# A change to a kernel

A Trainium2 kernel in raw Bass. Each change is traced through the code before it is run; then its result is given, and at the end why.

## The inputs

From the reference program:

~~~python
kernel_name = 'mk_audio_tower_d2_tok_aud1d256_r4_503f62'
~~~

The reference program's inputs, by name, type and shape:

~~~text
x: float32 [64, 8192]
L0_tok_w1: float32 [16, 2, 3]
L0_tok_b1: float32 [16]
L0_tok_g1: float32 [16]
L0_tok_be1: float32 [16]
L0_tok_m1: float32 [16]
L0_tok_v1: float32 [16]
L0_tok_w2: float32 [64, 16, 3]
L0_tok_b2: float32 [64]
L0_tok_g2: float32 [64]
L0_tok_be2: float32 [64]
L0_tok_m2: float32 [64]
L0_tok_v2: float32 [64]
L0_tok_wq: float32 [8, 64]
L0_tok_bq: float32 [8]
L0_tok_wk: float32 [8, 64]
L0_tok_bk: float32 [8]
L0_tok_wv: float32 [64, 64]
L0_tok_bv: float32 [64]
L0_tok_gamma: float32 []
L0_tok_w3: float32 [128, 64, 4]
L0_tok_b3: float32 [128]
L0_tok_g3: float32 [128]
L0_tok_be3: float32 [128]
L0_tok_m3: float32 [128]
L0_tok_v3: float32 [128]
L0_attn_qkv_weight: float32 [192, 64]
L0_attn_qkv_bias: float32 [192]
L0_attn_proj_weight: float32 [64, 64]
L0_attn_proj_bias: float32 [64]
L0_attn_bias_table: float32 [255, 8]
L0_ffn_W_fx: float32 [64, 512]
L0_ffn_b_fx: float32 [512]
L0_ffn_W_x: float32 [64, 512]
L0_ffn_b_x: float32 [512]
L0_ffn_W_slice: float32 [64, 64]
L0_ffn_b_slice: float32 [64]
L0_ffn_W_q: float32 [64, 64]
L0_ffn_W_k: float32 [64, 64]
L0_ffn_W_v: float32 [64, 64]
L0_ffn_W_out: float32 [512, 64]
L0_ffn_b_out: float32 [64]
L0_ffn_temperature: float32 [1, 8, 1, 1]
L1_attn_ln_g: float32 [64]
L1_attn_ln_b: float32 [64]
L1_attn_fwd_w_ih: float32 [192, 64]
L1_attn_fwd_w_hh: float32 [192, 64]
L1_attn_fwd_b_ih: float32 [192]
L1_attn_fwd_b_hh: float32 [192]
L1_attn_rev_w_ih: float32 [192, 64]
L1_attn_rev_w_hh: float32 [192, 64]
L1_attn_rev_b_ih: float32 [192]
L1_attn_rev_b_hh: float32 [192]
L1_attn_gate_w: float32 [64, 128]
L1_attn_gate_b: float32 [64]
L1_attn_out_w: float32 [64, 64]
L1_attn_out_b: float32 [64]
L1_ffn_Wg: float32 [64, 8]
L1_ffn_bg: float32 [8]
L1_ffn_bias: float32 [8]
L1_ffn_W1: float32 [8, 64, 128]
L1_ffn_b1: float32 [8, 128]
L1_ffn_W2: float32 [8, 128, 64]
L1_ffn_b2: float32 [8, 64]
~~~

## The kernel

This version passes the check below. Parts that the changes do not touch are left out, as marked.

~~~python
import numpy as np
import concourse.bass as bass
from concourse import mybir
F32 = mybir.dt.float32
U32 = mybir.dt.uint32
ALU = mybir.AluOpType
ACT = mybir.ActivationFunctionType
X = mybir.AxisListType.X
EPS = 1e-5
B, L, C = 64, 128, 64
NP = B // 2
HEADS, HD = 8, 8
G = 64
E = 8
LEN = 4096
# ... lines 16 to 27 left out
AT, WIDTH = {}, 0
for _n, _w in PARTS:
    AT[_n] = (WIDTH, _w)
# ... lines 31 to 38 left out
def build(nc, xp, consts, out):
    def sb(name, shape, dt=F32):
        return nc.alloc_sbuf_tensor(name, shape, dt)
    def sem(name):
        return nc.alloc_semaphore(name)
    cst = sb("cst", [128, HOME_WIDTH])
    def c(name, a=0, b=None):
        o, w = ON[name]
        return cst[:, o + a:o + (w if b is None else b)]
    eye = c("eye")
    h = sb("h", [128, B, C])
    xc = sb("xc", [128, B, C])
    big1 = sb("big1", [128, 2 * LEN])
    big2 = sb("big2", [128, 2 * LEN])
    pt = [nc.alloc_psum_tensor(f"bank{l}", [128, 4 * 512], F32) for l in range(2)]
    def T(l, k, n=1):
        return pt[l][:, 512 * k:512 * (k + n)]
# ... lines 56 to 59 left out
    half_neg, eps = sb("half_neg", [128, 1]), sb("eps", [128, 1])
    spare = sb("spare", [128, 32])
    one, one_set = sb("one", [128, 1]), sem("one_set")
# ... lines 63 to 66 left out
    conv_loaded, loaded = sem("conv_consts_loaded"), sem("consts_loaded")
    x_loaded = [sem("x_loaded0"), sem("x_loaded1")]
    bn_var, bn_rs, bn_scale, bn_shift = sem("bn_var"), sem("bn_rsqrt"), sem("bn_scale"), sem("bn_shift")
    w_scaled, pads_zero = sem("conv_weights_scaled"), sem("pads_zero")
    c1_sum, c1_max, h1_ready = sem("conv1_sum"), sem("conv1_max"), sem("h1_ready")
    c2_sum, c2_max, h2_ready = sem("conv2_sum"), sem("conv2_max"), sem("h2_ready")
    stored = sem("out_stored")
    b_copy, b_proj, b_q, b_k, b_v = (sem("1b_" + n) for n in ("h2_copied", "projected", "q_ready", "k_ready", "v_ready"))
    b_energy, b_max, b_exp, b_rs, b_norm = (sem("1b_" + n) for n in ("energy", "max", "exp", "rsum", "normed"))
    b_pT, b_pTc, b_att, b_h3, b_c3, b_h = (sem("1b_" + n) for n in ("pT", "pT_copied", "attended", "h3_ready", "conv3", "h_written"))
    gbv_ready = sem("gamma_bv_ready")
    gbv = sb("gbv", [128, 1])
    def big2_bufs(at, cols, n=2):
# ... lines 80 to 85 left out
    JA = 8
# ... lines 87 to 92 left out
    def stage1a_pe(pe):
        def conv1(ii, k):
            j, w, g = ii * 4 + k, k // 2, k % 2
            if g == 0:
                pe.wait_ge(x_loaded[w], ii * 48 + 48)
# ... lines 98 to 103 left out
        def turn(ii, k):
# ... lines 105 to 108 left out
            else:
                pe.wait_ge(c1_max, JA * 4 + 2)
# ... lines 111 to 121 left out
    def stage1a_dve(v):
# ... lines 123 to 129 left out
        def turn(i, g):
            if g == 0:
                max1(i, 1)
                if isinstance(i, int) and i == JA // 2 - 1:
                    v.wait_ge(loaded, 16)
                    setup3_rows_dve(v)
                    nc.vector.tensor_scalar(a_bqs[:, :], c("a_bq"), -HD ** -0.5, None, ALU.mult).then_inc(a_setup, 1)
                    nc.vector.tensor_scalar(c("a_bias"), c("a_bias"), -1.0, None, ALU.mult).then_inc(a_setup, 1)
# ... lines 138 to 150 left out
        nc.vector.tensor_tensor(bn_s[:, 16:80], bn_s[:, 16:80], c("bn_g", 16, 80), ALU.mult).then_inc(bn_scale, 1)
        v.wait_ge(bn_scale, 4)
        w2v = c("w2").rearrange("p (a c) -> p a c", c=64)
        nc.vector.tensor_tensor(w2v, w2v, bn_s[:, 16:80].unsqueeze(1).to_broadcast([128, 2, 64]), ALU.mult).then_inc(w_scaled, 1)
        turns(v, 2, turn)
    def stage1a_act(act):
        def relu1(i, g):
            act.wait_ge(c1_max, i * 8 + (g * 4 + 6))
            for p in range(4):
                raw, to, bias = h1raw[g][32 * p:32 * (p + 1), :], taps[:, 4 * g + p, :], bn_t[32 * p:32 * (p + 1), 0:1]
                nc.scalar.activation(to[0:32, 1:512], raw[:, 0:511], ACT.Relu, bias=bias)
                nc.scalar.activation(to[32:64, :], raw, ACT.Relu, bias=bias)
                nc.scalar.activation(to[64:96, 0:511], raw[:, 1:512], ACT.Relu, bias=bias).then_inc(h1_ready, 1)
        def turn(i, g):
# ... lines 165 to 169 left out
            nc.scalar.activation(h2all[:, bass.ds(i * 8 + 4 * g, 4), :], h2raw[g].rearrange("p (r n) -> p r n", r=4),
                                 ACT.Relu, bias=bn_t[:, 1:2]).then_inc(h2_ready, 1)
# ... lines 172 to 175 left out
    NG = NP // 4
    rowsum, rowsq, rstd = sb("rowsum", [128, B]), sb("rowsq", [128, B]), sb("rstd", [128, B])
    eps_var = sb("eps_var", [128, B])
    squares = [sb(f"squares{k}", [128, 16 * C]) for k in range(2)]
    ln_sum, ln_cent, ln_sq, ln_var, ln_eps, ln_rstd = (sem("ln_" + n) for n in ("sum", "centred", "squared", "var", "eps", "rstd"))
    LN = [0, NG, NG + NP // 2, NG + NP, NG + NP + B // 8]
    def part(t, first, n):
        return t[:, bass.ds(first, n)]
    def centre(v, num, first, n, src):
        nc.vector.tensor_reduce(part(rowsum, first, n), part(src, first, n), X, ALU.add).then_inc(ln_sum, 1)
        v.wait_ge(ln_sum, num)
        nc.vector.scalar_tensor_tensor(part(xc, first, n), part(rowsum, first, n).unsqueeze(2).to_broadcast([128, n, C]), -1.0 / C,
                                       part(src, first, n), ALU.mult, ALU.add).then_inc(ln_cent, 1)
    def square(act, num, first, n, parity):
        act.wait_ge(ln_cent, num)
        act.wait_ge(ln_var, num)
        nc.scalar.activation(squares[parity][:, 0:C * n].rearrange("p (b c) -> p b c", c=C), part(xc, first, n), ACT.Square,
                             scale=C ** -0.5).then_inc(ln_sq, 1)
    def variance(v, num, first, n, parity):
        v.wait_ge(ln_sq, num)
        nc.vector.tensor_reduce(part(rowsq, first, n), squares[parity][:, 0:C * n].rearrange("p (b c) -> p b c", c=C), X, ALU.add).then_inc(ln_var, 1)
    def rsqrt(pool, num, first, n):
        pool.wait_ge(ln_var, num + 2)
        nc.gpsimd.tensor_tensor(part(eps_var, first, n), part(rowsq, first, n), eps[:, 0:1].to_broadcast([128, n]), ALU.add).then_inc(ln_eps, 1)
        pool.wait_ge(ln_eps, num)
        nc.gpsimd.tensor_tensor(part(rstd, first, n), part(eps_var, first, n), half_neg[:, 0:1].to_broadcast([128, n]), ALU.pow).then_inc(ln_rstd, 1)
    def stage1b_pool(pool):
        pool.wait_ge(h2_ready, JA + 2)
# ... lines 204 to 209 left out
    def rstd_of(first, n):
        return rstd[:, bass.ds(first, n)].unsqueeze(2).to_broadcast([128, n, C])
# ... lines 212 to 228 left out
    def stage1b_pe(pe):
        def slot(i, t):
            ig, tg, _ = back8(i, t, 7)
            if there(ig, N1):
                g, part, par = ig * 2 + (tg // 4 + 1), tg % 4, tg // 4
# ... lines 234 to 277 left out
    def stage1b_dve(v):
        def copy(i, t, first=False):
# ... lines 280 to 318 left out
        v.wait_ge(h2_ready, JA + 2)
        for k in range(2):
            nc.vector.memset(h3g[k], 0.0).then_inc(pads_zero, 1)
        copy(0, 0, first=True)
        v.wait_ge(pads_zero, 4)
        pipelined1(v, slot)
    def stage1b_act(act):
        def slot(i, t):
            ig, tg, _ = back8(i, t, 10)
            if tg % 4 == 0 and there(ig, N1):
                act.wait_ge(b_c3, ig * 2 + (tg // 4 + 1))
                nc.scalar.activation(h[:, bass.ds(ig * 16 + 2 * tg, 8), :].rearrange("p (r s) c -> p s r c", s=2),
                                     bank(7).rearrange("p (s r c) -> p s r c", s=2, r=4), ACT.Identity,
                                     bias=bn_t[:, 2:3], scale=bn_s[:, 82:83]).then_inc(b_h, 1)
# ... lines 333 to 340 left out
            if there(ij, N1):
                act.wait_ge(b_max, n)
                for k in range(2):
                    m = nc.scalar.activation(bP[tj % 2][:, 128 * k:128 * (k + 1)], bank(3 + tj % 2)[:, 128 * k:128 * (k + 1)], ACT.Exp,
                                             bias=bmx[tj % 2][:, k:k + 1], accum_out=bsum[tj % 2][:, k:k + 1])
# ... lines 346 to 364 left out
    (a_xs_r, a_t_r, a_xT_r, a_qkv_r, a_q_r, a_v_r, a_k_r, a_kz_r, a_sc_r, a_mx_r, a_e_r, a_rs_r, a_n_r, a_pt_r, a_ptd_r, a_pta_r,
     a_av_r, a_oT_r, a_pr_r, a_h_r) = (sem("2_" + n) for n in (
         "rows", "rowsT", "rowsT_copied", "qkv", "q_ready", "v_ready", "k_ready", "k_spread", "scores", "max", "exp", "rsum", "normed",
         "pT", "pT_copied_by_vector", "pT_copied_by_scalar", "attended", "heads_outT", "projected", "h_written"))
    m_loaded, LOADED7 = sem("more_consts_loaded"), 21 * 16
    a_setup, a_pb_ps, a_pb_r, a_ones = sem("2_constants"), sem("2_pb_product"), sem("2_pb"), sem("2_ones")
    N2 = NP // 2
    def back(i, t, d):
        return (i, t - d) if t >= d else (i - 1, t - d + 8)
    def exists(i, d, last=N2 - 1):
# ... lines 375 to 389 left out
    def stage2_pool(pool):
        def rows(i, l, first=False):
            n = i * 2 + (l + 1)
            hp = h[:, bass.ds(i * 4 + 2 * l, 2), :]
# ... lines 394 to 396 left out
            nc.gpsimd.tensor_tensor(xs[l].rearrange("p (b c) -> p b c", c=C), xc[:, bass.ds(i * 4 + 2 * l, 2), :],
                                    rstd_of(i * 4 + 2 * l, 2), ALU.mult).then_inc(a_xs_r, 1)
        def spread(i, l):
# ... lines 400 to 402 left out
            nc.gpsimd.tensor_tensor(a_kz[l].rearrange("p (h k) -> p h k", h=4), a_k[l].unsqueeze(1).to_broadcast([128, 4, 128]),
                                    a_m4[:, :].unsqueeze(2).to_broadcast([128, 4, 128]), ALU.mult).then_inc(a_kz_r, 1)
        def normed(i, t):
            pool.wait_ge(a_rs_r, i * 8 + (t + 1))
            P = a_P[t % 4].rearrange("p (j k) -> p j k", j=4)
            nc.gpsimd.tensor_tensor(P, P, a_rs[t % 4].unsqueeze(2).to_broadcast([128, 4, 128]), ALU.mult).then_inc(a_n_r, 1)
        def finish(i):
            rsqrt(pool, i + (LN[1] + 1), i * 4, 4)
        def slot(i, t):
# ... lines 412 to 421 left out
            if isinstance(i, int) and i == N2:
                if t == 0:
                    pool.wait_ge(ln_rstd, LN[1] + 1)
                    pool.wait_ge(a_t_r, NP)
# ... lines 426 to 436 left out
    def stage2_pe(pe):
        def rows(i, l):
# ... lines 439 to 441 left out
            nc.tensor.transpose(bank(2)[:, 0:128], xs[l], eye).then_inc(a_t_r, 1)
# ... lines 443 to 462 left out
        def bias(t):
            nc.tensor.matmul(scores_bank(t), eye, c("a_bias", 512, 1024), start=False, stop=True).then_inc(a_sc_r, 1)
# ... lines 465 to 526 left out
    def stage2_act(act):
# ... lines 528 to 530 left out
        def queries(i, l):
            act.wait_ge(a_qkv_r, i * 2 + (l + 1))
            nc.scalar.activation(a_q[l], bank(2)[:, 128:256], ACT.Identity, bias=a_bqs[:, 0:1], scale=-HD ** -0.5).then_inc(a_q_r, 1)
# ... lines 534 to 575 left out
    def stage2_dve(v):
# ... lines 577 to 579 left out
        def slot(i, t):
# ... lines 581 to 606 left out
            if u == 0 and exists(i, -1, N2 - 1):
                v.wait_ge(a_pr_r, i * 2 + (l - 1))
                hp = h[:, bass.ds(i * 4 + (2 * l - 4), 2), :]
                nc.vector.tensor_tensor(hp, hp, bank(3)[:, 128:256].rearrange("p (b c) -> p b c", c=C), ALU.add).then_inc(a_h_r, 1)
# ... lines 611 to 629 left out
    f_still, f_zero = sem("3_ones_and_zeros"), sem("3_weights_zeroed")
    f_dve, f_pe = sem("3_setup_vector"), sem("3_setup_products")
    (f_xs_r, f_xs1_r, f_t_r, f_xT_r, f_lg_r, f_mx_r, f_sub_r, f_exp_r, f_sum_r, f_rs_r, f_w_r, f_wt_r, f_s_r, f_wT_r, f_nr_r, f_nr2_r,
     f_tk_r, f_tt_r, f_tT_r, f_u_r, f_uc_r, f_vw_r, f_vwc_r, f_l_r, f_lmx_r, f_ls_r, f_e_r, f_et_r, f_ET_r, f_zp_r, f_er_r, f_Z_r,
     f_ot_r, f_h_r) = (sem("3_" + n) for n in (
# ... lines 635 to 638 left out
    f_go = sem("3_operands_seen")
# ... lines 640 to 648 left out
    def setup3_rows_dve(v):
# ... lines 650 to 652 left out
        for raw, b, to, at in (("f_fxT", "f_bfxT", fFT, 0), ("f_xT", "f_bxT", fXT, 8)):
            part = fsum[:, at:at + 8]
# ... lines 655 to 658 left out
    def setup3_middle_dve(v):
# ... lines 660 to 665 left out
        step(nc.vector.scalar_tensor_tensor(bs, c("f_bslice")[0:64].unsqueeze(1).to_broadcast([64, 8, 64]), 1.0 / C,
                                            heads(T(0, 2)[0:64, :]), ALU.mult, ALU.add))
        step(nc.vector.tensor_tensor(bs, bs, fti[0:64, :].unsqueeze(2).to_broadcast([64, 8, 64]), ALU.mult))
        bs = heads(fX[64:128, 512:1024])
        step(nc.vector.scalar_tensor_tensor(bs, c("f_bslice")[64:128].unsqueeze(1).to_broadcast([64, 8, 64]), 1.0 / C,
                                            heads(T(0, 3)[64:128, :]), ALU.mult, ALU.add))
        step(nc.vector.tensor_tensor(bs, bs, fti[64:128, :].unsqueeze(2).to_broadcast([64, 8, 64]), ALU.mult))
    def setup3_mixed_dve(v):
# ... lines 674 to 676 left out
        step(nc.vector.tensor_scalar(f_bd[:, :], eye, c("f_bout"), float(C), ALU.mult, ALU.mult))
    def setup3_last_dve(v):
        step = setup3_step(v, [16])
        v.wait_ge(f_pe, 3)
        for s in range(2):
            r = slice(64 * s, 64 * s + 64)
            step(nc.vector.tensor_scalar(fA[r, 512 * s:512 * (s + 1)], T(0, 0)[r, :], 64.0 ** -0.5, None, ALU.mult))
# ... lines 684 to 711 left out
    def pipelined3(engine, slot):
# ... lines 713 to 716 left out
        with engine.Fori(2, N2 - 1) as i:
            for l in range(2):
                slot(i, l)
        for i in (N2 - 1, N2, N2 + 1):
# ... lines 721 to 727 left out
    def stage3_pool(pool, start=None):
        def rows(i, l, n, first=False):
            hp = h[:, bass.ds(i * 4 + 2 * l, 2), :]
            nc.gpsimd.tensor_tensor(hp, hp, f_bo[:, :].rearrange("p (b c) -> p b c", b=2), ALU.add)
            if not first:
                pool.wait_ge(f_t_r, n - 2)
            nc.gpsimd.tensor_tensor(xs[l].rearrange("p (b c) -> p b c", c=C), xc[:, bass.ds(i * 4 + 2 * l, 2), :],
                                    rstd_of(i * 4 + 2 * l, 2), ALU.mult).then_inc(f_xs_r, 1)
        def rows_plus_1(i, l, n):
            pool.wait_ge(f_xs_r, n)
            pool.wait_ge(f_s_r, n)
            nc.gpsimd.tensor_tensor(f_xs1[l].rearrange("p (s c) -> p s c", s=2)[:, :, 0:64], xs[l].rearrange("p (s c) -> p s c", s=2),
                                    one[:, 0:1].unsqueeze(1).to_broadcast([128, 2, 64]), ALU.add).then_inc(f_xs1_r, 1)
        def weights(i, l, n):
            pool.wait_ge(f_rs_r, n)
            for s in range(2):
                w = f_w[l][:, 512 * s:512 * (s + 1)].rearrange("p (h g) -> p h g", g=64)
# ... lines 745 to 771 stand in the diff
            pool.sem_inc(r_go, 1)
            nc.gpsimd.tensor_tensor(hp, hp, c("g_bout").rearrange("p (b c) -> p b c", b=4), ALU.add).then_inc(r_bias, 1)
        def slot(i, l):
            a, b = job(i, l, 1), job(i, l, 2)
            if exists(b[0], 0):
                pool.wait_ge(f_xs1_r, b[2] - 2)
                rows(*b)
            if exists(a[0], 0):
# ... lines 780 to 790 stand in the diff
                rows(0, l, l + 1, first=True)
            rows_plus_1(0, 0, 1)
        elif start == 1:
            weights(0, 0, 1)
        else:
            pipelined3(pool, slot)
    def stage3_pe(pe, start=None):
        def rows(i, l, n):
            bank = T(0, 0) if isinstance(n, int) and n == 1 else T(1, 3)
            pe.wait_ge(f_xs_r, n)
            nc.tensor.transpose(bank[:, 128:256], xs[l], eye).then_inc(f_t_r, 1)
        def logits(i, l, n):
# ... lines 803 to 816 left out
        def weightsT(i, l, n):
            if l or exists(i, -1):
                pe.wait_ge(f_ls_r, n - 1)
            for k in range(8):
                m = nc.tensor.transpose(T(1, k // 4)[:, 128 * (k % 4):128 * (k % 4) + 128], f_w[l][:, 128 * k:128 * k + 128], eye)
                if k % 4 == 3:
                    m.then_inc(f_wt_r, 1)
        def tokensT(i, l, n):
# ... lines 825 to 827 left out
            for k in range(4):
                m = nc.tensor.transpose(T(1, 2)[:, 128 * k:128 * k + 128], f_tk[l][:, 128 * k:128 * k + 128], eye)
            m.then_inc(f_tt_r, 1)
        def mixed(i, l, n):
            pe.wait_ge(f_tT_r, n)
            pe.sem_inc(f_go, 1)
# ... lines 834 to 838 left out
        def values(i, l, n, more):
            if more:
                pe.wait_ge(f_sub_r, n + 1)
                pe.sem_inc(f_go, 1)
# ... lines 843 to 848 left out
        def pairs(i, l, n):
            pe.wait_ge(f_wT_r, n * 2)
            pe.wait_ge(f_uc_r, n)
            pe.sem_inc(f_go, 1)
# ... lines 853 to 857 left out
        def pairsT(i, l, n):
# ... lines 859 to 861 left out
            for k in range(4):
                m = nc.tensor.transpose(T(1, 3)[:, 128 * k:128 * k + 128], f_le[l][:, 128 * k:128 * k + 128], eye)
            m.then_inc(f_et_r, 1)
        def attended(i, l, n):
            pe.wait_ge(f_vwc_r, n)
            pe.wait_ge(f_ET_r, n)
            pe.sem_inc(f_go, 1)
            for s, h, j, p, q, r in PARTS3:
                rows = slice(64 * r, 64 * r + 64)
                o, at = 128 * (2 * s + q) + 64 * p, 72 * (4 * s + 2 * q + p)
                m = nc.tensor.matmul(regions()[64 * p:64 * p + 64, r, 2 * s + q, 0:65], f_ET[l][rows, o:o + 64], f_vw[l][rows, at:at + 65],
# ... lines 873 to 914 left out
    def stage3_act(act, start=None):
        def rowsT(i, l, n):
            bank = T(0, 0) if isinstance(n, int) and n == 1 else T(1, 3)
            act.wait_ge(f_t_r, n)
            nc.scalar.activation(xT[l], bank[:, 128:256], ACT.Identity, bias=one[:, 0:1]).then_inc(f_xT_r, 1)
# ... lines 920 to 925 left out
        def slot(i, l):
# ... lines 927 to 947 left out
            if not l and exists(i, -2):
                square(act, i + (LN[2] - 1), i * 4 - 8, 4, 0)
# ... lines 950 to 956 left out
    def stage3_dve(v, start=None):
        def shifted(i, l, n):
# ... lines 959 to 962 left out
            nc.vector.tensor_tensor(f_w[l].rearrange("p (h g) -> p h g", g=64), lg, f_mx[l].unsqueeze(2).to_broadcast([128, 16, 64]),
# ... lines 964 to 970 left out
        def tokens(i, l, n):
# ... lines 972 to 977 left out
            nc.vector.tensor_tensor(f_tk[l].rearrange("p (j s c) -> p s j c", j=4, s=2), regions()[:, :, :, 0:64],
                                    nr.unsqueeze(3).to_broadcast([128, 2, 4, 64]), ALU.mult).then_inc(f_tk_r, 1)
        def pairs_shifted(i, l, n):
# ... lines 981 to 985 left out
            nc.vector.tensor_tensor(f_le[l].rearrange("p (s j k) -> p s j k", s=2, k=64), pairs,
                                    mx.unsqueeze(3).to_broadcast([128, 2, 4, 64]), ALU.subtract).then_inc(f_ls_r, 1)
        def attended_scaled(i, l, n):
# ... lines 989 to 992 left out
            nc.vector.tensor_tensor(f_Z[l].rearrange("p (x b c) -> p b x c", b=2, c=64), regions()[:, :, :, 0:64],
                                    zr.unsqueeze(3).to_broadcast([128, 2, 4, 64]), ALU.mult).then_inc(f_Z_r, 1)
        def slot(i, l):
# ... lines 996 to 1000 left out
            if exists(xi, 0):
                v.wait_ge(f_ot_r, x)
                hp = h[:, bass.ds(xi * 4 + 2 * xl, 2), :]
                nc.vector.tensor_tensor(hp, hp, T(1, 3)[:, 0:128].rearrange("p (b c) -> p b c", c=C), ALU.add).then_inc(f_h_r, 1)
# ... lines 1005 to 1008 left out
                rrsum(*a)
            if exists(y[0], 0):
                attended_scaled(*y)
            if not l and exists(i, -2):
                variance(v, i + (LN[2] - 1), i * 4 - 8, 4, 0)
            if l and exists(i, -1):
                v.wait_ge(f_h_r, i * 2 + 2)
                centre(v, i + LN[2], i * 4 - 4, 4, h)
        if start == 0:
            shifted(0, 0, 1)
        elif start == 1:
            rsum(0, 0, 1)
# ... lines 1021 to 1069 stand in the diff
        [sb(f"g_{n}{u}", [128, B]) for u in range(2)] for n in ("set", "r", "z", "omz", "t", "t2", "n", "a", "b", "h"))
    (g_setup, g_rp, g_hp, g_zp, g_rr, g_zr, g_tr, g_t2r, g_nr, g_ar, g_br, g_hr, g_yr) = (sem("5_" + n) for n in (
# ... lines 1072 to 1080 stand in the diff
                                 start=start, stop=True, skip_group_check=True)
        return m
    def gru_pe(pe):
        def steps(i, last):
            for st in range(UN):
                u, group, col = st % 2, st // GS, B * (st % GS)
                n = i * UN + st
                R, Z = (T(group, k)[:, col:col + B] for k in range(2))
                HN = T(u, 3)[:, 0:B]
                pe.wait_ge(g_br, n + 1)
                gru_products(R, 0, g_b[1 - u], False)
                gru_products(HN, 2, g_b[1 - u], True)
                pe.wait_ge(g_ar, n + 1)
                gru_products(R, 0, g_a[1 - u], False).then_inc(g_rp, 1)
                gru_products(HN, 2, g_a[1 - u], False).then_inc(g_hp, 1)
                pe.wait_ge(g_hr, n + 1)
                gru_products(Z, 1, g_hs[1 - u], False).then_inc(g_zp, 1)
                more = st % GS < 6 and not (last and group == 1)
                if more:
                    gru_x(st % GS // 2, st % 2, 1 - group, i * UN + GS * (group + 1))
                nc.tensor.matmul(T(1 - u, 3)[:, 128:384 if more else 512], c("g_hh", 0, 128), c("m_w1", 0, 256 if more else 384),
                                 start=True, stop=True, skip_group_check=True)
        for gate in range(3):
            for half in range(2):
                gru_x(gate, half, 0, 0)
        with pe.Fori(0, L // UN - 1) as i:
            steps(i, False)
        steps(L // UN - 1, True)
    def gru_act(act):
        with act.Fori(0, L // UN) as i:
            for st in range(UN):
                u, n = st % 2, i * UN + (st + 1)
                group, col = st // GS, B * (st % GS)
                act.wait_ge(g_rp, n)
                nc.scalar.activation(g_r[u][:, :], T(group, 0)[:, col:col + B], ACT.Sigmoid, bias=g_bias[:, 0:1]).then_inc(g_rr, 1)
                act.wait_ge(g_zp, n)
                nc.scalar.activation(g_z[u][:, :], T(group, 1)[:, col:col + B], ACT.Sigmoid, bias=g_bias[:, 1:2])
                nc.scalar.activation(g_omz[u][:, :], T(group, 1)[:, col:col + B], ACT.Sigmoid, bias=g_nbz[:, 0:1], scale=-1.0).then_inc(g_zr, 1)
                act.wait_ge(g_t2r, n)
                nc.scalar.activation(g_n[u][:, :], g_t2[u][:, :], ACT.Tanh, bias=c("g_bih", 2, 3)).then_inc(g_nr, 1)
    def gru_dve(v):
        with v.Fori(0, L // UN) as i:
            for st in range(UN):
                u, n = st % 2, i * UN + (st + 1)
                group, col = st // GS, B * (st % GS)
                v.wait_ge(g_hp, n)
                v.wait_ge(g_rr, n)
                nc.vector.scalar_tensor_tensor(g_t[u][:, :], T(u, 3)[:, 0:B], c("g_bhh", 2, 3), g_r[u][:, :], ALU.add, ALU.mult).then_inc(g_tr, 1)
                v.wait_ge(g_tr, n)
                nc.vector.tensor_tensor(g_t2[u][:, :], T(group, 2)[:, col:col + B], g_t[u][:, :], ALU.add).then_inc(g_t2r, 1)
                v.wait_ge(g_zr, n)
                v.wait_ge(g_hr, n)
                v.wait_ge(g_yr, n)
                nc.vector.tensor_tensor(g_b[u][:, :], g_z[u][:, :], g_hs[1 - u][:, :], ALU.mult).then_inc(g_br, 1)
                v.wait_ge(g_nr, n)
                nc.vector.tensor_tensor(g_a[u][:, :], g_omz[u][:, :], g_n[u][:, :], ALU.mult).then_inc(g_ar, 1)
                v.wait_ge(g_ar, n + 1)
                nc.vector.tensor_tensor(g_hs[u][:, :], g_a[u][:, :], g_b[u][:, :], ALU.add).then_inc(g_hr, 1)
    def gru_pool(pool):
        with pool.Fori(0, L // UN) as i:
            for st in range(UN):
                u = st % 2
# ... lines 1143 to 1149 stand in the diff
    o_p, o_g, o_c, o_r, o_o, o_h = (sem("6_" + n) for n in ("products", "gate", "gated", "reverse", "projected", "h_written"))
    gate_diff = cst[:, ON["g_gate"][0]:ON["g_gate"][0] + 128]
    N6 = NJ4 // 4
    def pipelined6(engine, slot):
        for q in range(4):
            slot(0, q)
        with engine.Fori(1, N6 - 1) as i:
            for q in range(4):
                slot(i, q)
        for q in range(4):
            slot(N6 - 1, q)
        for q in range(2):
            slot(N6, q)
    def stage6_pe(pe):
        def products(i, q):
            nc.tensor.matmul(T(q // 2, q % 2), gate_diff, ys[:, :, bass.ds(i * 16 + 4 * q, 4)].rearrange("p t b -> p b t"),
                             start=True, stop=True).then_inc(o_p, 1)
        def slot(i, q):
# ... lines 1168 to 1171 left out
            if there(i, N6):
                n, l = i * 4 + (q + 1), q % 2
                pe.wait_ge(o_h, n)
                pe.wait_ge(o_r, n)
                pe.wait_ge(o_c, n + 2)
                for b in range(4):
                    m = nc.tensor.matmul(T(l, 2)[:, 64 * b:64 * b + 64], cb[l][:, 128 * b:128 * b + 128], c("g_out"), start=True, stop=True)
                m.then_inc(o_o, 1)
# ... lines 1180 to 1188 left out
    def stage6_act(act):
        def slot(i, q):
            if there(i, N6):
                n, l = i * 4 + (q + 1), q % 2
                act.wait_ge(o_p, n)
                act.wait_ge(o_c, n)
                nc.scalar.activation(gg[l], T(q // 2, q % 2)[0:64, :], ACT.Sigmoid, bias=c("g_bgate")[0:64]).then_inc(o_g, 1)
                act.wait_ge(o_o, n)
                nc.scalar.activation(cb[l][64:128, :].rearrange("p (b t) -> p b t", b=4),
                                     ys[64:128, :, bass.ds(i * 16 + 4 * q, 4)].rearrange("p t b -> p b t"), ACT.Identity).then_inc(o_r, 1)
            if q == 1 and there(i if not isinstance(i, int) else i - 1, N6):
                square(act, i * 2 + LN[3], i * 16 - 8, 8, 1)
            if q == 3 and there(i, N6):
                square(act, i * 2 + (LN[3] + 1), i * 16, 8, 0)
# ... lines 1203 to 1209 left out
    def stage6_dve(v):
        def slot(i, q):
            before = there(i if not isinstance(i, int) else i - 1, N6)
            if there(i, N6):
                n, l = i * 4 + (q + 1), q % 2
                v.wait_ge(o_o, n)
                v.wait_ge(o_g, n)
                nc.vector.tensor_tensor(cb[l][0:64, :], T(q // 2, q % 2)[64:128, :], gg[l], ALU.mult).then_inc(o_c, 1)
            if (q and there(i, N6)) or (q == 0 and before):
                v.wait_ge(o_o, i * 4 + (q + 2))
                hp = h[:, bass.ds(i * 16 + (4 * q - 4), 4), :]
                nc.vector.tensor_tensor(hp, hp, T((q + 1) % 2, 2)[:, 0:256].rearrange("p (b c) -> p b c", c=C), ALU.add).then_inc(o_h, 1)
            if q == 0 and before:
                v.wait_ge(o_h, i * 4 + 2)
                centre(v, i * 2 + LN[3], i * 16 - 8, 8, h)
            if q == 2 and there(i, N6):
                v.wait_ge(o_h, i * 4 + 4)
                centre(v, i * 2 + (LN[3] + 1), i * 16, 8, h)
            if q == 1 and before:
                variance(v, i * 2 + LN[3], i * 16 - 8, 8, 1)
            if q == 3 and there(i, N6):
                variance(v, i * 2 + (LN[3] + 1), i * 16, 8, 0)
            if isinstance(i, int) and i == N6 - 1 and q == 1:
                first = [0]
# ... lines 1234 to 1248 left out
    (m_xs_r, m_t_r, m_xT_r, m_lg_r, m_d_r, m_wt_r, m_cw_r, m_ct_r, m_cT_r, m_step, m_hp, m_ra, m_yp, m_y_r, m_acc_r, m_hacc_r,
     m_b2_r, m_hb_r, m_h_r) = (
        sem("7_" + n) for n in ("rows", "rowsT", "rowsT_copied", "gate_logits", "top_diff", "top_weights", "combine", "combineT",
                                "combineT_copied", "gate_steps", "hidden", "relu", "expert_out", "expert_weighted", "experts_added",
                                "h_experts_added", "bias2", "h_bias_added", "h_written"))
    m_setup_ps, m_setup = sem("7_centred_products"), sem("7_centred")
    m_made = sem("7_bias_tables")
    mean_of = sb("mean_of", [128, 128])
    STEPS7 = 23
    def setup7_pe(pe):
        pe.wait_ge(m_made, MADE7)
        pe.wait_ge(m_setup, 3)
# ... lines 1261 to 1265 left out
    def setup7_dve(v):
        v.wait_ge(m_setup_ps, 1)
        for k in range(2):
            nc.vector.tensor_copy(c("m_w1", 512 * k, 512 * (k + 1)), T(0, 1 + k)).then_inc(m_setup, 1)
        nc.vector.tensor_copy(c("m_g"), T(0, 3)[:, 0:16]).then_inc(m_setup, 1)
# ... lines 1271 to 1282 left out
    def stage7_pool(pool, start=False):
        def rows(J, l):
            if not isinstance(J, int) or J >= 2:
                pool.wait_ge(m_t_r, J - 1)
            nc.gpsimd.tensor_tensor(m_xs[l].rearrange("p (b c) -> p b c", c=C), xc[:, bass.ds(J * 8, 8), :],
                                    rstd_of(J * 8, 8), ALU.mult).then_inc(m_xs_r, 1)
        def job(J, l):
# ... lines 1290 to 1300 left out
            hp = h[:, bass.ds(J * 8, 8), :]
            nc.gpsimd.tensor_tensor(hp, hp, m_acc[l].rearrange("p (b c) -> p b c", c=C), ALU.add).then_inc(m_hacc_r, 1)
# ... lines 1303 to 1323 left out
    def combineT7_pe(pe, J, l, bank):
        pe.wait_ge(m_cw_r, J + 1)
        nc.tensor.matmul(bank[0:64, 128:256], m_cw[l], eye, start=True, stop=True).then_inc(m_ct_r, 1)
    def rowsT7_act(act, J, l, bank):
# ... lines 1328 to 1330 left out
        nc.scalar.activation(m_xT[l], bank, ACT.Identity, bias=one[:, 0:1]).then_inc(m_xT_r, 1)
# ... lines 1332 to 1341 left out
    def first7_pe(k):
# ... lines 1343 to 1345 left out
        elif k == 1:
            pe.wait_ge(m_setup, 6)
# ... lines 1348 to 1358 left out
    def stage7_pe(pe):
        def first(J, l, g):
# ... lines 1361 to 1402 left out
        pe.wait_ge(o_h, NJ4 + 2)
# ... lines 1404 to 1460 left out
    def stage7_dve(v):
        def weighted(J, l, e):
# ... lines 1463 to 1473 left out
            w = m_cw[l].rearrange("p (b e) -> p b e", e=8)[:, :, e:e + 1].to_broadcast([128, 8, 64])
            nc.vector.tensor_tensor(m_ye[e % 4].rearrange("p (b c) -> p b c", c=C), out_bank(e).rearrange("p (b c) -> p b c", c=C), w,
                                    ALU.mult).then_inc(m_y_r, 1)
        def bias(J):
            v.wait_ge(m_b2_r, J + 1)
            hp = h[:, bass.ds(J * 8, 8), :]
            nc.vector.tensor_tensor(hp, hp, T(1, 3).rearrange("p (b c) -> p b c", c=C), ALU.add).then_inc(m_hb_r, 1)
        def last(J, l):
            v.wait_ge(m_y_r, J * 8 + 8)
            v.wait_ge(m_hacc_r, J + 1)
            hp = h[:, bass.ds(J * 8, 8), :]
            nc.vector.tensor_tensor(hp, hp, m_ye[3].rearrange("p (b c) -> p b c", c=C), ALU.add).then_inc(m_h_r, 1)
        def job(J, l):
# ... lines 1487 to 1490 left out
            if not isinstance(J, int) or J:
                last(J - 1, 1 - l)
# ... lines 1493 to 1496 left out
            bias(J)
# ... lines 1498 to 1504 left out
        last(NJ7 - 1, 1)
    m_bg, m_bg_r = sb("m_bgs", [128, 64]), sem("7_gate_bias")
    def experts7_load(sp):
        def at(name, a, n):
            o = AT[name][0] + a
            return slice(o, o + n)
        sp.wait_ge(m_made, 2)
        o = AT["a_p"][0]
        for k in range(8):
            sp.dma_start(a_pp[32 * (k % 4):32 * (k % 4) + 8, 64 * (k // 4):64 * (k // 4) + 64],
                         consts[8 * k:8 * k + 8, o:o + 64]).then_inc(m_loaded, 16)
        for name, n in (("iota", 8), ("m_b1", 8), ("m_w2", 512)):
            sp.dma_start(c(name), consts[:, at(name, 0, n)]).then_inc(m_loaded, 16)
        for s in range(2):
            r = slice(64 * s, 64 * s + 64)
            sp.dma_start(c("m_w1")[r], consts[r, at("m_w1", 1024 * s, 1024)]).then_inc(m_loaded, 16)
        for b in range(8):
            sp.dma_start(c("m_b2", 64 * b, 64 * b + 64)[8 * b:8 * b + 8],
                         consts[0:1, at("m_b2", 0, 512)].rearrange("p (e c) -> (p e) c", e=8)).then_inc(m_loaded, 16)
    def setup7_pool(pool):
        pool.wait_ge(loaded, 16)
        pool.wait_ge(m_loaded, LOADED7)
        for k in range(2):
            nc.gpsimd.tensor_tensor(c("m_bd", 512 * k, 512 * k + 512).rearrange("p (e h) -> p e h", e=4),
                                    eye.unsqueeze(1).to_broadcast([128, 4, 128]),
                                    c("m_b1", 4 * k, 4 * k + 4).unsqueeze(2).to_broadcast([128, 4, 128]), ALU.mult).then_inc(m_made, 1)
    def setup7_centre_dve(v):
        nc.vector.memset(c("centre"), 0.0).then_inc(m_setup, 1)
        v.wait_ge(m_setup, 1)
        for s in range(2):
            r = slice(64 * s, 64 * s + 64)
            nc.vector.tensor_scalar(c("centre", 64 * s, 64 * s + 64)[r], eye[r, r], -1.0 / C, None, ALU.add).then_inc(m_setup, 1)
    MADE7 = 5
    with nc.Block() as block:
        @block.sync
        def _(sp):
            front = AT["eye"][0]
            sp.dma_start(cst[:, 0:front], consts[:, 0:front]).then_inc(conv_loaded, 16)
            for i in range(JA // 2):
                if i >= 2:
                    sp.wait_ge(c1_max, 8 * (i - 1) + 2)
                for t in range(3):
                    sp.dma_start(xin[i % 2][32 * t:32 * (t + 1), :], xp[i, :, t:t + LEN]).then_inc(x_loaded[i % 2], 16)
                if i == 1:
# ... lines 1549 to 1554 stand in the diff
            sp.wait_ge(stored, 16 * NJ7)
        @block.gpsimd
        def _(pool):
            nc.gpsimd.memset(a_pp[:, :], 0.0).then_inc(m_made, 1)
            nc.gpsimd.memset(c("m_b2"), 0.0).then_inc(m_made, 1)
            nc.gpsimd.memset(mean_of[:, :], 1.0 / C).then_inc(m_made, 1)
            nc.gpsimd.memset(half_neg[:, :], -0.5)
            nc.gpsimd.memset(eps[:, :], EPS).then_inc(bn_var, 1)
            nc.gpsimd.memset(one[:, :], 1.0).then_inc(one_set, 1)
            pool.wait_ge(conv_loaded, 16)
            nc.gpsimd.tensor_scalar(bn_s[:, :], c("bn_v"), EPS, None, ALU.add).then_inc(bn_var, 1)
            pool.wait_ge(bn_var, 2)
            for a, b in ((0, 16), (80, 83), (16, 80)):
                nc.gpsimd.tensor_tensor(bn_s[:, a:b], bn_s[:, a:b], half_neg[:, 0:1].to_broadcast([128, b - a]), ALU.pow).then_inc(bn_rs, 1)
            for t in (fA, fB, fX):
                nc.gpsimd.memset(t[:, :], 0.0).then_inc(f_zero, 1)
            setup7_pool(pool)
            stage1b_pool(pool)
            pool.wait_ge(ln_rstd, LN[1])
            stage2_pool(pool)
# ... lines 1575 to 1582 stand in the diff
            pool.wait_ge(ln_rstd, LN[3] + 1)
            stage7_pool(pool, start=True)
            with pool.Fori(1, NJ4 // 2) as i:
                rsqrt(pool, i + (LN[3] + 1), i * 8, 8)
            pool.wait_ge(ln_rstd, LN[4])
            stage7_pool(pool)
        @block.vector
        def _(v):
# ... lines 1591 to 1597 stand in the diff
            v.wait_ge(bn_rs, 1)
            nc.vector.tensor_tensor(bn_s[:, 0:16], bn_s[:, 0:16], c("bn_g", 0, 16), ALU.mult).then_inc(bn_scale, 1)
            v.wait_ge(bn_scale, 2)
            nc.vector.tensor_tensor(w1s[:, :].rearrange("p (a c) -> p a c", c=16), c("w1").rearrange("p (a c) -> p a c", c=16),
                                    bn_s[:, 0:16].unsqueeze(1).to_broadcast([128, 16, 16]), ALU.mult).then_inc(w_scaled, 1)
            v.wait_ge(bn_rs, 2)
            nc.vector.tensor_tensor(bn_s[:, 80:83], bn_s[:, 80:83], c("bn_g", 80, 83), ALU.mult).then_inc(bn_scale, 1)
            v.wait_ge(bn_scale, 3)
            nc.vector.tensor_tensor(bn_t[:, :], bn_t[:, :], bn_s[:, 80:83], ALU.mult).then_inc(bn_shift, 1)
            v.wait_ge(bn_shift, 1)
            nc.vector.tensor_tensor(bn_t[:, :], bn_t[:, :], c("bn_be"), ALU.add).then_inc(bn_shift, 1)
            stage1a_dve(v)
            nc.vector.tensor_scalar(gbv[:, :], c("bv"), c("gamma"), None, ALU.mult).then_inc(gbv_ready, 1)
# ... lines 1611 to 1615 left out
            setup3_last_dve(v)
            for l in range(2):
                nc.vector.memset(a_v[l], 0.0).then_inc(a_ones, 1)
            v.wait_ge(a_setup, 3)
            stage2_dve(v)
            v.wait_ge(a_h_r, NP + 3)
            v.wait_ge(f_still, 4)
            stage3_dve(v)
            for u in range(2):
                nc.vector.memset(g_hs[u][:, :], 0.0).then_inc(g_setup, 1)
            nc.vector.memset(g_a[1][:, :], 0.0).then_inc(g_ar, 1)
            nc.vector.memset(g_b[1][:, :], 0.0).then_inc(g_br, 1)
            nc.vector.tensor_tensor(g_bias[:, :], c("g_bih"), c("g_bhh"), ALU.add).then_inc(g_setup, 1)
# ... lines 1629 to 1636 stand in the diff
            stage7_dve(v)
        @block.tensor
        def _(pe):
            stage1a_pe(pe)
            pe.wait_ge(loaded, 16)
            pe.wait_ge(h2_ready, JA + 2)
            nc.tensor.matmul(T(1, 3)[:, 0:128], c("a_bv"), c("a_p"), start=True, stop=True).then_inc(a_pb_ps, 1)
            setup3_middle_pe(pe)
            stage1b_pe(pe)
            setup3_last_pe(pe)
            pe.wait_ge(a_pb_r, 1)
            pe.wait_ge(b_h, NG + 1)
            stage2_pe(pe)
# ... lines 1650 to 1659 stand in the diff
            stage6_pe(pe)
            stage7_pe(pe)
        @block.scalar
        def _(act):
            stage1a_act(act)
            act.wait_ge(loaded, 16)
            stage1b_act(act)
            act.wait_ge(a_ones, 2)
            act.wait_ge(a_setup, 2)
            stage2_act(act)
            act.wait_ge(f_still, 4)
            act.wait_ge(one_set, 1)
            stage3_act(act)
            act.wait_ge(f_h_r, NP + 2)
# ... lines 1674 to 1679 left out
def lay_out(w):
    big = np.zeros((128, WIDTH), np.float32)
    def put(name, a):
        a = np.asarray(a, np.float32)
        o, n = AT[name]
# ... lines 1685 to 1695 left out
    put("eye", np.eye(128))
# ... lines 1697 to 1708 left out
    for n, part in (("v", "v"), ("g", "g")):
        a1, a2, a3 = (np.asarray(w[f"L0_tok_{part}{k}"]) for k in (1, 2, 3))
        put("bn_" + n, np.concatenate([rows(a1), rows(a2), col(np.tile(a1, 8)), col(np.tile(a2, 2)), col(a3)], 1))
    for n, part in (("b", "b"), ("m", "m"), ("be", "be")):
        a1, a2, a3 = (np.asarray(w[f"L0_tok_{part}{k}"]) for k in (1, 2, 3))
# ... lines 1714 to 1761 left out
    put("g_lng", col(np.tile(w[a + "ln_g"], 2)))
    put("g_lnb", col(np.tile(w[a + "ln_b"], 2)))
# ... lines 1764 to 1799 left out
~~~

## The check

Each version is built for the chip and then run in the instruction-level simulator with its race detector on. The run must end, and the outputs must be finite and agree with the reference within bounds. A version can fail by a data race, a semaphore race, a deadlock, NaN or inf, wrong values, a read of memory that it has not written, or a refusal by the build. The simulator fills memory that was never written with NaN and refuses most reads of bytes that still belong to an earlier tile.

## Change 1, to the kernel above

~~~diff
--- before.py
+++ after.py
@@ -745,27 +745,25 @@
                 nc.gpsimd.tensor_tensor(w, w, f_rs[l][:, 8 * s:8 * s + 8].unsqueeze(2).to_broadcast([128, 8, 64]), ALU.mult).then_inc(f_w_r, 1)
         def second_norm(i):
             first = (i - 2) * 4
-            q, r = part(rstd2, first, 4), part(rstd, first, 4)
-            for k in range(2):
-                if k == 0:
-                    pool.wait_ge(ln_rstd, i + (LN[2] - 1))
-                else:
-                    pool.wait_ge(r_n2, i * 5 - 9)
-                    pool.sem_inc(r_go, 1)
-                nc.gpsimd.tensor_tensor(q, part(rowsq, first, 4) if k == 0 else q, r, ALU.mult).then_inc(r_n2, 1)
-            pool.wait_ge(r_n2, i * 5 - 8)
-            pool.sem_inc(r_go, 1)
-            nc.gpsimd.tensor_tensor(q, q, eps[:, 0:1].to_broadcast([128, 4]), ALU.add).then_inc(r_n2, 1)
-            pool.wait_ge(r_n2, i * 5 - 7)
+            q = part(rstd2, first, 4)
+            pool.wait_ge(ln_var, i + (LN[2] + 1))
+            nc.gpsimd.tensor_tensor(q, part(rowsq, first, 4), eps2[:, 0:1].to_broadcast([128, 4]), ALU.add).then_inc(r_n2, 1)
+            pool.wait_ge(r_n2, i * 2 - 3)
             pool.sem_inc(r_go, 1)
             nc.gpsimd.tensor_tensor(q, q, half_neg[:, 0:1].to_broadcast([128, 4]), ALU.pow).then_inc(r_n2, 1)
-            pool.wait_ge(r_n2, i * 5 - 6)
+        def twice_normed(i):
+            first = (i - 2) * 4
+            pool.wait_ge(r_n2, i * 2 - 2)
+            pool.wait_ge(r_x1_r, i - 1)
             pool.sem_inc(r_go, 1)
-            nc.gpsimd.tensor_tensor(q, q, r, ALU.mult).then_inc(r_n2, 1)
+            rows = part(xc, first, 4)
+            nc.gpsimd.tensor_tensor(rows, rows, part(rstd2, first, 4).unsqueeze(2).to_broadcast([128, 4, C]), ALU.mult).then_inc(r_dup, 1)
+        def once_normed(i):
+            first = (i - 2) * 4
+            pool.wait_ge(ln_rstd, i + (LN[2] - 1))
+            nc.gpsimd.tensor_tensor(r_x1, part(xc, first, 4), rstd_of(first, 4), ALU.mult).then_inc(r_x1_r, 1)
         def residual(i):
-            first = (i - 2) * 4
-            hp = part(h, first, 4)
-            nc.gpsimd.tensor_tensor(r_x1, part(xc, first, 4), rstd_of(first, 4), ALU.mult).then_inc(r_x1_r, 1)
+            hp = part(h, (i - 2) * 4, 4)
             pool.wait_ge(r_x1_r, i - 1)
             nc.gpsimd.tensor_tensor(hp, hp, r_x1, ALU.add).then_inc(r_res, 1)
             pool.wait_ge(r_res, i - 1)
@@ -780,11 +778,18 @@
                 rows_plus_1(*a)
             if exists(a[0], 0):
                 weights(*a)
+            last = isinstance(i, int) and i > N2
             if not l and exists(i, -2):
+                second_norm(i)
+                if last:
+                    residual(i - 1)
                 rsqrt(pool, i + (LN[2] - 1), i * 4 - 8, 4)
-                second_norm(i)
             if l and exists(i, -2):
-                residual(i)
+                once_normed(i)
+                if not last:
+                    twice_normed(i)
+                if last or not isinstance(i, int) or i < N2:
+                    residual(i)
         if start == 0:
             pool.wait_ge(f_dve, SETUP3)
             for l in range(2):
@@ -1021,49 +1026,39 @@
             rrsum(0, 0, 1)
         else:
             pipelined3(v, slot)
-    xg = big1[:, :].rearrange("p (t b) -> p t b", b=B)
+    xg = big1[:, 0:32 * L].rearrange("p (t q) -> p t q", q=32)
     ys = big2[:, :].rearrange("p (t b) -> p t b", b=B)
     r_x1_r, r_res, r_bias, r_n2 = sem("4_normed"), sem("4_residual"), sem("6_bias_added"), sem("4_second_norm_steps")
     r_go = sem("4_step_seen")
     rstd2, r_x1 = sb("rstd2", [128, B]), squares[1][:, 256:512].rearrange("p (b c) -> p b c", b=4)
-    r_dup, r_t, r_xgf, r_xgr = sem("4_rows"), sem("4_rowsT"), sem("4_forward"), sem("4_reverse")
-    r_rows = [squares[k][:, 0:256].rearrange("p (b c) -> p b c", b=4) for k in range(2)]
+    r_dup, r_t, r_xg, r_last_r = sem("4_rows"), sem("4_rowsT"), sem("4_x_ready"), sem("4_last_rows")
+    r_last = squares[0][:, 512:768].rearrange("p (b c) -> p b c", b=4)
     NJ4 = B // 4
-    def stage4_pool(pool):
-        with pool.Fori(0, NJ4 // 2) as i:
-            for l in range(2):
-                n = i * 2 + (l + 1)
-                pool.wait_ge(r_t, n)
-                nc.gpsimd.tensor_tensor(r_rows[l], xc[:, bass.ds(i * 8 + 4 * l, 4), :], rstd2[:, bass.ds(i * 8 + 4 * l, 4)].unsqueeze(2).to_broadcast([128, 4, C]), ALU.mult).then_inc(r_dup, 1)
-    def stage4_pe(pe):
-        with pe.Fori(0, NJ4 // 2) as i:
-            for l in range(2):
-                n = i * 2 + (l + 1)
-                pe.wait_ge(r_dup, n)
-                pe.wait_ge(r_xgf, n)
-                pe.wait_ge(r_xgr, n)
-                for b in range(4):
-                    for d in range(2):
-                        to = T(l, 0)[64 * d:64 * d + 64, 128 * b:128 * b + 128]
-                        if b == 0 or d:
-                            m = nc.tensor.matmul(to, r_rows[l][:, b, :], eye, start=True, stop=True)
-                        else:
-                            nc.tensor.transpose(to, r_rows[l][:, b, :], eye)
-                m.then_inc(r_t, 1)
+    eps2, g_lng2 = sb("eps2", [128, 1]), sb("g_lng2", [128, 1])
+    g_ihs = sb("g_ih_exchanged", [128, 3 * 128])
+    def stage4_pe(pe, groups):
+        for g in groups:
+            pe.wait_ge(r_dup, 9 + min(g, 6))
+            if g == 7:
+                pe.wait_ge(r_last_r, 2)
+            if g >= 4:
+                pe.wait_ge(r_xg, g - 3)
+            for k in range(4):
+                q = 4 * g + k
+                to = T(1, g % 4)[:, 128 * k:128 * k + 128]
+                nc.tensor.transpose(to[0:64, :], xc[:, q, :], eye)
+                m = nc.tensor.matmul(to[64:128, :], r_last[:, k, :] if g == 7 else xc[:, 32 + q, :], eye[:, ::-1], start=True, stop=True)
+            m.then_inc(r_t, 1)
     def stage4_act(act):
-        with act.Fori(0, NJ4 // 2) as i:
-            for l in range(2):
-                act.wait_ge(r_t, i * 2 + (l + 3))
-                nc.scalar.activation(xg[0:64, :, bass.ds(i * 8 + 4 * l, 4)].rearrange("p t b -> p b t"),
-                                     T(l, 0)[0:64, :].rearrange("p (b t) -> p b t", b=4), ACT.Identity,
-                                     bias=c("g_lnb")[0:64], scale=c("g_lng")[0:64]).then_inc(r_xgf, 1)
+        act.wait_ge(r_last_r, 1)
+        for g in range(8):
+            act.wait_ge(r_t, g + 1)
+            nc.scalar.activation(xg[:, :, 4 * g:4 * g + 4].rearrange("p t q -> p q t"), T(1, g % 4).rearrange("p (q t) -> p q t", q=4),
+                                 ACT.Identity, bias=c("g_lnb"), scale=g_lng2[:, 0:1]).then_inc(r_xg, 1)
     def stage4_dve(v):
-        with v.Fori(0, NJ4 // 2) as i:
-            for l in range(2):
-                v.wait_ge(r_t, i * 2 + (l + 3))
-                nc.vector.tensor_scalar(xg[64:128, :, bass.ds(i * 8 + 4 * l, 4)].rearrange("p t b -> p b t"),
-                                        T(l, 0)[64:128, :].rearrange("p (b t) -> p b t", b=4)[:, :, ::-1],
-                                        c("g_lng")[64:128], c("g_lnb")[64:128], ALU.mult, ALU.add).then_inc(r_xgr, 1)
+        nc.vector.tensor_scalar(g_lng2[:, :], c("g_lng"), (1.0 + EPS) ** -0.5, None, ALU.mult).then_inc(r_last_r, 1)
+        v.wait_ge(r_n2, NP)
+        nc.vector.tensor_tensor(r_last, xc[:, B - 4:B, :], rstd2[:, B - 4:B].unsqueeze(2).to_broadcast([128, 4, C]), ALU.mult).then_inc(r_last_r, 1)
     UN = 16
     g_bias, g_nbz = sb("g_bias", [128, 3]), sb("g_nbz", [128, 1])
     g_set, g_r, g_z, g_omz, g_t, g_t2, g_n, g_a, g_b, g_hs = (
@@ -1072,9 +1067,12 @@
         "setup", "r_sum", "hn_sum", "z_sum", "r", "z", "gated", "n_sum", "n", "a", "b", "h", "stored"))
     GS = 8
     def gru_x(gate, half, group, first):
-        w = 64 * GS // 2
-        nc.tensor.matmul(T(group, gate)[:, w * half:w * (half + 1)], c("g_ih", 128 * gate, 128 * gate + 128),
-                         big1[:, bass.ds(first * B + w * half, w)], start=(half == 0), stop=True, skip_group_check=True)
+        to = T(group, gate)[:, 256 * half:256 * half + 256].rearrange("c (t s q) -> c t s q", s=2, q=32)
+        for s in range(2):
+            at = first + 4 * half if s == 0 else (-1) * first + (L - 4 - 4 * half)
+            x = big1[:, bass.ds(at * 32, 128)].rearrange("c (t q) -> c t q", q=32)
+            w = c("g_ih", 128 * gate, 128 * gate + 128) if s == 0 else g_ihs[:, 128 * gate:128 * gate + 128]
+            nc.tensor.matmul(to[:, ::-1, 1, :] if s else to[:, :, 0, :], w, x, start=(half == 0 and s == 0), stop=True, skip_group_check=True)
     def gru_products(to, gate, state, start):
         for d in range(2):
             m = nc.tensor.matmul(to[64 * d:64 * d + 64, :], c("g_hh", 128 * gate + 64 * d, 128 * gate + 64 * d + 64), state[:, :],
@@ -1143,7 +1141,8 @@
                 t = i * UN + st
                 pool.wait_ge(g_ar, t + 2)
                 nc.gpsimd.tensor_tensor(big2[0:64, bass.ds(t * B, B)], g_a[u][0:64, :], g_b[u][0:64, :], ALU.add)
-                nc.gpsimd.tensor_tensor(big2[64:128, bass.ds((i * (-UN) + (L - 1 - st)) * B, B)], g_a[u][64:128, :], g_b[u][64:128, :],
+                a, b = (g[u][64:128, :].rearrange("p (s q) -> p s q", s=2)[:, ::-1, :] for g in (g_a, g_b))
+                nc.gpsimd.tensor_tensor(big2[64:128, bass.ds((i * (-UN) + (L - 1 - st)) * B, B)].rearrange("p (s q) -> p s q", s=2), a, b,
                                         ALU.add).then_inc(g_yr, 1)
     gg = [big1[0:64, 512 * l:512 * (l + 1)] for l in range(2)]
     cb = [big1[:, 1024 + 512 * l:1024 + 512 * (l + 1)] for l in range(2)]
@@ -1549,6 +1548,10 @@
                     same = AT["m_w1"][0]
                     sp.dma_start(cst[:, front:same], consts[:, front:same]).then_inc(loaded, 16)
                     experts7_load(sp)
+            sp.wait_ge(x_loaded[0], JA // 4 * 48)
+            o = AT["g_ih"][0]
+            for s in range(2):
+                sp.dma_start(g_ihs[64 * s:64 * s + 64, :], consts[64 - 64 * s:128 - 64 * s, o:o + 384]).then_inc(x_loaded[0], 16)
             with sp.Fori(0, NJ7) as j:
                 sp.wait_ge(m_h_r, j + 1)
                 sp.dma_start(out[bass.ds(j * 8, 8), :, :].rearrange("b l c -> l b c"), h[:, bass.ds(j * 8, 8), :]).then_inc(stored, 16)
@@ -1575,8 +1578,6 @@
             pool.wait_ge(ln_rstd, LN[2])
             pool.wait_ge(f_still, 4)
             stage3_pool(pool)
-            pool.wait_ge(r_n2, NP // 2 * 5)
-            stage4_pool(pool)
             pool.wait_ge(f_h_r, NP + 2)
             gru_pool(pool)
             rsqrt(pool, LN[3] + 1, 0, 8)
@@ -1591,7 +1592,7 @@
             nc.vector.memset(taps[0:32, :, 0:1], 0.0).then_inc(pads_zero, 1)
             nc.vector.memset(taps[64:96, :, 511:512], 0.0).then_inc(pads_zero, 1)
             for k, (credited, n) in enumerate(((c1_max, 2), (c2_max, 4), (h1_ready, 8), (h2_ready, 2), (b_h3, 1), (b_h, 1), (ln_var, 2), (a_h_r, 3), (a_oT_r, 2), (f_h_r, 2), (f_s_r, 2),
-                                               (r_t, 2), (r_xgf, 2), (r_xgr, 2), (g_yr, 2), (o_h, 2), (o_c, 2), (o_o, 2))):
+                                               (g_yr, 2), (o_h, 2), (o_c, 2), (o_o, 2))):
                 nc.vector.memset(spare[:, k:k + 1], 0.0).then_inc(credited, n)
             v.wait_ge(conv_loaded, 16)
             nc.vector.tensor_tensor(bn_t[:, :], c("bn_b"), c("bn_m"), ALU.subtract).then_inc(bn_scale, 1)
@@ -1629,8 +1630,8 @@
             nc.vector.tensor_tensor(m_bg[:, :], c("m_bg"), c("m_bias"), ALU.add).then_inc(m_bg_r, 1)
             v.wait_ge(g_setup, 3)
             nc.vector.tensor_scalar(g_nbz[:, :], g_bias[:, 1:2], -1.0, None, ALU.mult).then_inc(g_hr, 1)
+            stage4_dve(v)
             setup7_dve(v)
-            stage4_dve(v)
             gru_dve(v)
             v.wait_ge(r_bias, NP // 2)
             stage6_dve(v)
@@ -1650,10 +1651,12 @@
             pe.wait_ge(a_h_r, NP + 3)
             stage3_pe(pe)
             pe.wait_ge(f_h_r, NP + 2)
+            stage4_pe(pe, range(7))
             setup7_pe(pe)
-            stage4_pe(pe)
-            pe.wait_ge(r_xgf, NJ4 + 2)
-            pe.wait_ge(r_xgr, NJ4 + 2)
+            stage4_pe(pe, range(7, 8))
+            pe.wait_ge(x_loaded[0], JA // 4 * 48 + 32)
+            pe.wait_ge(r_xg, 8)
+            pe.wait_ge(m_setup, 6)
             gru_pe(pe)
             pe.wait_ge(g_yr, L + 2)
             pe.wait_ge(g_hr, L + 1)
~~~

### Trace

1. The hunks in order.
   - Pool `second_norm`: now two steps, reading `rowsq` and the new `eps2`, writing `rstd2`, with `r_n2` counted by 2. `once_normed` and `twice_normed` are split out, and `twice_normed` scales `xc` in place and increments `r_dup`.
   - Pool `slot`: new order, with `residual` delayed at the tail.
   - Stage 4: `xg` becomes `[128, L, 32]` in `big1`. New `r_last` in `squares[0]`, `eps2`, `g_lng2`, `g_ihs`, `r_xg`, `r_last_r`. PE uses banks `T(1, 0..3)`.
   - `gru_x`: four matmuls per gate and group, with reversed output and `g_ihs`.
   - `gru_pool`: reverse half exchanged.
   - SP: two loads of `g_ihs` on `x_loaded[0]`.
   - Pool block: loses `stage4_pool` and its wait.
   - Vector credits: `r_t`, `r_xgf`, `r_xgr` dropped.
   - Vector and PE order of `stage4` against `setup7` changes.

2. Algebra of `second_norm`. With v the variance in `rowsq`, the old code formed (v·r)·r + EPS, raised it to -0.5, then multiplied by r, where r = (v+EPS)^-0.5. This equals 1/sqrt(v(1+EPS)+EPS²) = (1+EPS)^-0.5 · (v + EPS²/(1+EPS))^-0.5. The first factor is the new `g_lng2`: `c("g_lng"), (1.0 + EPS) ** -0.5`. The second needs `eps2` to hold EPS²/(1+EPS) in all 128 partitions. The form is right, provided that constant is in memory.

3. Counts of `second_norm`. i runs 2 to N2+1 = 17, 16 trips. At i=2 the wait is `r_n2 >= 1` after the first add, and `twice_normed` waits for 2. At i=9 they are 15 and 16; at i=17 the first is 31. The total is 32 = NP, which `v.wait_ge(r_n2, NP)` meets. `ln_var >= i + LN[2] + 1` is the number `rsqrt` already waits for, `num + 2` with num = i+LN[2]-1. The waits are consistent.

4. Is `r_x1` overwritten before it is used? `once_normed(i)` writes it at l=1, and `residual(i)` reads it in that slot while i < 16. At i=16 the residual is skipped, and at i=17, l=0 `residual(16)` runs, waiting `r_x1_r >= 15` and then `r_res >= 15`, which stands before the bias add. `once_normed(17)` follows on the same engine after that wait. `residual(17)` waits for 16. Closed by those two waits.

5. Does `twice_normed` clobber `xc` under `once_normed`? It waits `pool.wait_ge(r_x1_r, i - 1)`: at i=2, one increment, given by `once_normed(2)`. Closed. It runs for i=2..16, so `r_dup` ends at 15.

6. `stage4_pe`. For g=0 the reads are `xc` rows 0..3 and 32..35; the second is row group 8, finished by the ninth `r_dup`, and the wait is 9. At g=3 the rows are 44..47 and the wait 12. At g=6 rows 56..59 need 15, and the wait is 15. At g=7 rows 28..31 need 8, and the last four come from `r_last` after `r_last_r >= 2`. Bank reuse: g=4 waits `r_xg >= 1`, which frees `T(1, 0)`. Both halves of each 128-column piece are full writes to disjoint partition quadrants, each starting its own accumulation. These counts hold.

7. `r_last` sits at `squares[0][:, 512:768]`. `square` in stage 3 uses n=4, columns 0..255, and stage 6 uses n=8, columns 0..511. No overlap. `g_lng2` is written by Vector with the first `r_last_r`; `stage4_act` waits `act.wait_ge(r_last_r, 1)`. Closed.

8. `gru_x`. Forward at = first + 4·half; reverse at = 124 - first - 4·half. For first=0, half=1: 4 and 120, each 128 columns of `big1`, inside 4096. For first=120, half=1: 124 and 0. Output `[:, ::-1, 1, :]` puts descending time in ascending slots. `start` holds only for half 0, s 0, which clears the bank's bits; the others write disjoint columns with bits clear. Consistent.

9. `g_ihs` load. SP waits `x_loaded[0] >= 96`, the full total of the trips i=0 and 2 at 48 each, then adds 2·16 = 32. PE waits `JA // 4 * 48 + 32` = 128. The old wait values lie at or below 96, so no earlier wait is met by new increments. The `g_ih` columns come straight from `consts` in DRAM. Closed.

10. PE order: `setup7_pe` writes `T(0, 1..3)` while stage 4 uses `T(1, ...)`, and `m_setup >= 6` precedes `gru_pe`, so the first `gru_x` into group 0 comes after Vector's copies. Closed.

11. Who writes each new buffer before its first read? `rstd2`: Pool's own add. `g_ihs`: SP, two halves of 64 partitions. `g_lng2`: Vector. `eps2`: allocated by `sb("eps2", [128, 1])` and read by `eps2[:, 0:1].to_broadcast([128, 4])` at i=2. Pool's start block is printed in full: memsets of `a_pp`, `m_b2`, `mean_of`, `half_neg` (-0.5), `eps` (EPS), `one` (1.0), then `fA`, `fB`, `fX`. None names `eps2`. No hunk adds a write of it, and `eps2` is a new name, so an unchanged omitted line cannot be what fills it. `eps` is another tensor. The first trip therefore reads never-written bytes, which the check fills with NaN. `rstd2` would be NaN in every row, then `xc`, `xg` and the GRU.

12. Weighing. The waits, banks and indices of the printed changes hold. The riskiest ordering, `xc` scaled in place, is closed by `r_x1_r`. The missing initialisation of `eps2` is reached on every schedule at the first `second_norm`, before stage 4 begins. The forecast is a failure on a read of unwritten memory; NaN in an output would be only its consequence.

Verdict before the run: it reads memory that it has not written, or goes out of bounds (chance of passing: 3 in 100).

### Result

The version read memory that it had not written, or went out of bounds.

~~~text
RuntimeError: Attempt to read data for sbuf tensor eps2 (id: 36) accessed memory that's uninitialized
~~~

## Trying a fix

Step 11 of the trace found this fault: the message's `eps2` is the tensor read by the first add in `second_norm`, and no line writes it. A repair has to supply EPS²/(1+EPS), the value of step 2, in Pool's start block beside `half_neg`.

~~~diff
--- before.py
+++ after.py
@@ -1563,4 +1563,5 @@
             nc.gpsimd.memset(mean_of[:, :], 1.0 / C).then_inc(m_made, 1)
             nc.gpsimd.memset(half_neg[:, :], -0.5)
+            nc.gpsimd.memset(eps2[:, :], EPS ** 2 / (1.0 + EPS))
             nc.gpsimd.memset(eps[:, :], EPS).then_inc(bn_var, 1)
             nc.gpsimd.memset(one[:, :], 1.0).then_inc(one_set, 1)
~~~

The memset fills all 128 partitions with the constant that the factored square root needs. It stands before the `eps` memset, whose `bn_var` increment Pool waits for, just as `half_neg` does, so the later reads are ordered and no count changes. The remaining risk is a race or a wrong value in the rearranged stage 4 or the exchanged GRU halves, which the early stop may have hidden; the printed counts speak against it. Chance of passing: 85 in 100.

The patched version failed with a data race.

~~~text
RaceCondition: Serialization hazard (Pool instruction with Q7 core 4 reading SBUF partitions 64-79 then Pool instruction with Q7 core 0 reading SBUF partitions 64-79): the earlier instruction is Pool instruction #584 and engine Pool is only synchronized with Pool instructions through #583 when the current instruction issues; two Q7 cores both reading, or both writing, the same 16 SBUF partitions at the same time can corrupt data and hang the Pool engine (seen on trn2 hardware). Make the Pool engine wait for the earlier instruction's completion before it issues the current one.
Earlier instruction:
I-650 :  PL TensorTensor out=[dt.float32@h_set+3840:[[4096, 128], [1, 256]]] in=[dt.float32@h_set+3840:[[4096, 128], [1, 256]], dt.float32@cst_set+6888:[[10504, 128], [1, 256]]] op=AluOpType.add  update:S[6_bias_added]++1
Current instruction:
[cut]
~~~

### A second try, on top of the first

The run shows that the first fault is gone; a second one that it hid now appears. Instruction #584 is the bias add in `residual`: `h_set+3840` is row 60 of 64 columns, so i=17, the last call. It uses core 4 on partitions 64-79. The current instruction is cut; likely it is the add in `gru_pool` on `g_a[u][64:128, :]`, whose core 0 starts at partition 64. The change removed `stage4_pool` from between them, so `g_ar` no longer proves that add complete: `r_dup` now comes from earlier instructions, and no path into the loop carries the last `r_bias`. Pool must wait for it. `r_bias` rises once for i=2 to 17, 16 in all, which is `NP // 2`; one wait before `gru_pool` suffices.

~~~diff
--- before.py
+++ after.py
@@ -1580,4 +1580,5 @@
             pool.wait_ge(f_still, 4)
             stage3_pool(pool)
+            pool.wait_ge(r_bias, NP // 2)
             pool.wait_ge(f_h_r, NP + 2)
             gru_pool(pool)
~~~

Pool cannot enter `gru_pool` until all 16 bias adds have completed, so no full-height add can overlap the half-height ones that count cores from partition 64. The wait cannot deadlock: Pool itself has issued every increment before it, and it is the count that Vector already awaits before `stage6_dve`. What remains is a further race or a wrong value in stage 4 or the GRU that this stop hid; the counts traced there hold. Chance of passing: 82 in 100.

The patched version passed the check.

The pass confirms the two patches together: `eps2` is written, and the last bias add is complete before `gru_pool` begins. The patched version was not run on a chip. Both lines cure their faults and keep the change whole. What is given up is the start of `gru_pool` before that add ends. The current instruction is cut from the message, but it has core 0 on partitions 64-79, and of the printed Pool code behind the new wait only the add on `g_a[u][64:128, :]` starts at partition 64.

## Why change 1 failed

The deciding rule of the first fault is the check's: most reads of memory that was never written are refused, the `eps2` add's among them. Before the change `second_norm` added `eps`, which the Pool block fills.

The second fault rests on another rule. The Trainium skill's page GPSIMD Engine Reference states that consecutive Pool instructions are no barrier between the Q7 cores. In a Pool compute instruction the cores are counted from the operand's start partition, so a full-height and a half-height operand can put two cores on the same 16 partitions. Before the change, PE waited for the `r_dup` of `stage4_pool`, which follows the bias adds on Pool, and `gru_pool` started behind that chain through `g_ar`.

On a chip (not run) the `eps2` add would take whatever those bytes hold, so the result would be undefined. The intended value is about 1e-10, so leftover zeros would nearly do, while a large leftover would spoil `rstd2`. The hazard of two cores is real on trn2.

The trace in hindsight. The forecast was right, and by the real cause of the first stop. Step 11 decided it, and it holds. The first stop said nothing of the later stages; the next run found a race there. Step 1 records that the Pool block loses `stage4_pool` and its wait, but no step asks what order went with them. So step 12's "The waits, banks and indices of the printed changes hold" is too wide: a wait on `r_bias` was missing.

Recounted, these agree: 16 trips giving 32 `r_n2`, 15 `r_dup`, 96 then 128 on `x_loaded[0]`, and `r_dup` waits of 9, 12 and 15. Step 10's PSUM targets of `setup7_pe` can be inferred only from the reads in `setup7_dve`, since its own matmuls are left out; step 9's "old wait values" rests on loop bounds partly left out. The patched version passed with both lines in place, which bears these steps out only as far as one check can.

To carry over. When a change introduces a new constant tensor in place of one already initialised, find the instruction that writes it under its new name before its first read, as well as checking the algebra it serves. When it removes a stage, ask which orderings between its neighbours that stage's waits and increments supplied.
